# Six-bank count build with 24-step laps, and the first layer-0 aggregation chunk moved into the build loop

A Trainium2 kernel in raw Bass, reviewed for correctness before it was run.

## The reference

~~~python
import numpy as np
import jax
import jax.numpy as jnp
def _softmax(x, axis=-1):
    return jax.nn.softmax(x, axis=axis)
def _gelu(x):
    return jax.nn.gelu(x, approximate=True)
def _silu(x):
    return jax.nn.silu(x)
def _sigmoid(x):
    return jax.nn.sigmoid(x)
def _layernorm(x, axis=-1, eps=1e-05):
    m = jnp.mean(x, axis=axis, keepdims=True)
    v = jnp.var(x, axis=axis, keepdims=True)
    return (x - m) / jnp.sqrt(v + eps)
def _scatter_add(tgt, idx, src, axis=0):
    return tgt.at[idx].add(src)
def _segment_sum(src, seg, n):
    return jax.ops.segment_sum(src, seg, n)
kernel_name = 'mk_gnn_preln_d2_gnn_r32_ab3197'
def setup_inputs(seed: int=0):
    np.random.seed(seed)
    _w = jnp.asarray
    def _rec_inputs():
        import jax
        import jax.numpy as jnp
        _gk = jax.random.key(seed)
        x = -0.0002117 + 1 * jax.random.normal(jax.random.fold_in(_gk, 1), (3125, 256), jnp.float32)
        src = jax.random.randint(jax.random.fold_in(_gk, 2), (50000,), 0, 3125, jnp.int32)
        dst = jax.random.randint(jax.random.fold_in(_gk, 3), (50000,), 0, 3125, jnp.int32)
        _o = jnp.argsort(dst, stable=True)
        src = src[_o]
        dst = dst[_o]
        return (x, src, dst)
    x, src, dst = _rec_inputs()
    def _L0_gnn_setup():
        import jax, jax.numpy as jnp
        import numpy as np
        N_NODES = 3125
        key = jax.random.key(seed)
        k1, k2, k3, k4 = jax.random.split(key, 4)
        feat = jax.random.normal(k1, (N_NODES, 256), dtype=jnp.float32)
        bound = float(np.sqrt(6.0 / (256 + 256)))
        weight1 = jax.random.uniform(k2, (256, 256), dtype=jnp.float32, minval=-bound, maxval=bound)
        src = jax.random.randint(k3, (50000,), 0, N_NODES, dtype=jnp.int64)
        dst = jax.random.randint(k4, (50000,), 0, N_NODES, dtype=jnp.int64)
        return {'feat': feat, 'weight1': weight1, 'src': src, 'dst': dst}
    _L0_gnn_all = _L0_gnn_setup()
    _L0_gnn_in = {k: v for k, v in _L0_gnn_all.items() if k in ('weight1',)}
    del _L0_gnn_all
    def _L1_gnn_setup():
        import jax, jax.numpy as jnp
        import numpy as np
        BN_EPS = 1e-05
        CHANNELS = [256, 512, 1024, 512, 256]
        def _bn(h, gamma, beta):
            m = h.mean(axis=0)
            v = h.var(axis=0)
            return gamma * (h - m) * jax.lax.rsqrt(v + BN_EPS) + beta
        key = jax.random.key(seed)
        N, E = (50000, 25000)
        ks = jax.random.split(key, 16)
        inp = {'x': jax.random.normal(ks[0], (N, CHANNELS[0]), dtype=jnp.float32), 'edge_index': jax.random.randint(ks[1], (2, E), 0, N, dtype=jnp.int32), 'eps': jnp.float32(0.1)}
        for i in range(4):
            cin, cout = (CHANNELS[i], CHANNELS[i + 1])
            inp[f'W{i + 1}'] = jax.random.normal(ks[2 + 3 * i], (cin, cout), dtype=jnp.float32) * (1.0 / np.sqrt(cin))
            inp[f'b{i + 1}'] = jnp.zeros((cout,), dtype=jnp.float32)
            if i < 3:
                inp[f'g{i + 1}'] = jnp.ones((cout,), dtype=jnp.float32)
                inp[f'beta{i + 1}'] = jnp.zeros((cout,), dtype=jnp.float32)
        return inp
    _L1_gnn_all = _L1_gnn_setup()
    _L1_gnn_in = {k: v for k, v in _L1_gnn_all.items() if k in ('eps', 'W1', 'b1', 'g1', 'beta1', 'W2', 'b2', 'g2', 'beta2', 'W3', 'b3', 'g3', 'beta3', 'W4', 'b4')}
    del _L1_gnn_all
    return {'x': x, 'src': src, 'dst': dst, 'L0_gnn_weight1': _L0_gnn_in['weight1'], 'L1_gnn_eps': _L1_gnn_in['eps'], 'L1_gnn_W1': _L1_gnn_in['W1'], 'L1_gnn_b1': _L1_gnn_in['b1'], 'L1_gnn_g1': _L1_gnn_in['g1'], 'L1_gnn_beta1': _L1_gnn_in['beta1'], 'L1_gnn_W2': _L1_gnn_in['W2'], 'L1_gnn_b2': _L1_gnn_in['b2'], 'L1_gnn_g2': _L1_gnn_in['g2'], 'L1_gnn_beta2': _L1_gnn_in['beta2'], 'L1_gnn_W3': _L1_gnn_in['W3'], 'L1_gnn_b3': _L1_gnn_in['b3'], 'L1_gnn_g3': _L1_gnn_in['g3'], 'L1_gnn_beta3': _L1_gnn_in['beta3'], 'L1_gnn_W4': _L1_gnn_in['W4'], 'L1_gnn_b4': _L1_gnn_in['b4']}
def reference(x, src, dst, L0_gnn_weight1, L1_gnn_eps, L1_gnn_W1, L1_gnn_b1, L1_gnn_g1, L1_gnn_beta1, L1_gnn_W2, L1_gnn_b2, L1_gnn_g2, L1_gnn_beta2, L1_gnn_W3, L1_gnn_b3, L1_gnn_g3, L1_gnn_beta3, L1_gnn_W4, L1_gnn_b4):
    import jax
    import jax.numpy as jnp
    def _L0_gnn_ref(feat, weight1, src, dst):
        import jax, jax.numpy as jnp
        import numpy as np
        N_NODES = 3125
        agg = jax.ops.segment_sum(feat[src], dst, num_segments=N_NODES)
        h = (agg + feat) @ weight1
        h = jax.nn.relu(h)
        return h
    def _L1_gnn_ref(x, edge_index, eps, W1, b1, g1, beta1, W2, b2, g2, beta2, W3, b3, g3, beta3, W4, b4):
        import jax, jax.numpy as jnp
        import numpy as np
        BN_EPS = 1e-05
        CHANNELS = [256, 512, 1024, 512, 256]
        def _bn(h, gamma, beta):
            m = h.mean(axis=0)
            v = h.var(axis=0)
            return gamma * (h - m) * jax.lax.rsqrt(v + BN_EPS) + beta
        src, dst = (edge_index[0], edge_index[1])
        agg = jax.ops.segment_sum(x[src], dst, num_segments=x.shape[0])
        h = (1.0 + eps) * x + agg
        h = jax.nn.elu(_bn(h @ W1 + b1, g1, beta1))
        h = jax.nn.elu(_bn(h @ W2 + b2, g2, beta2))
        h = jax.nn.elu(_bn(h @ W3 + b3, g3, beta3))
        return h @ W4 + b4
    edge_index = jnp.stack([src, dst])
    h = jnp.maximum(_layernorm(x, axis=-1), 0.0)
    x = x + _L0_gnn_ref(h, L0_gnn_weight1, src, dst)
    h = jnp.maximum(_layernorm(x, axis=-1), 0.0)
    x = x + _L1_gnn_ref(h, edge_index, L1_gnn_eps, L1_gnn_W1, L1_gnn_b1, L1_gnn_g1, L1_gnn_beta1, L1_gnn_W2, L1_gnn_b2, L1_gnn_g2, L1_gnn_beta2, L1_gnn_W3, L1_gnn_b3, L1_gnn_g3, L1_gnn_beta3, L1_gnn_W4, L1_gnn_b4)
    return x
_drawn_inputs = setup_inputs
def setup_inputs(seed=0):
    import zlib
    import numpy as np
    out = dict(_drawn_inputs(seed))
    spreads = {'L1_gnn_b1': (0.0, 0.8),
     'L1_gnn_g1': (1.0, 0.2),
     'L1_gnn_beta1': (0.0, 0.8),
     'L1_gnn_b2': (0.0, 0.8),
     'L1_gnn_g2': (1.0, 0.2),
     'L1_gnn_beta2': (0.0, 0.8),
     'L1_gnn_b3': (0.0, 0.8),
     'L1_gnn_g3': (1.0, 0.2),
     'L1_gnn_beta3': (0.0, 0.447),
     'L1_gnn_b4': (0.0, 0.378)}
    factors = {}
    for name, (base, spread) in spreads.items():
        noise = np.random.default_rng([zlib.crc32(name.encode()), seed]).standard_normal(out[name].shape)
        drawn = base * np.exp(spread * noise) if base else spread * noise
        out[name] = jnp.asarray(drawn.astype(out[name].dtype))
    for name, factor in factors.items():
        out[name] = (out[name] * factor).astype(out[name].dtype)
    return out
~~~

## The kernel before

This version passed the check below.

Parts that the change does not touch are left out, as marked.

~~~python
import concourse.bass as bass
from concourse import mybir
from contextlib import ExitStack
def gnn_two_layer_program(nc, x, src, dst, W0, eps, W1, b1, g1, be1, W2, b2, g2, be2, W3, b3, g3, be3, W4, b4, out):
    f32, f32r, f16, i32 = mybir.dt.float32, mybir.dt.float32r, mybir.dt.float16, mybir.dt.int32
    ALU, ACT, AX = mybir.AluOpType, mybir.ActivationFunctionType, mybir.AxisListType
    N, D = x.shape
    E = src.shape[0]
    P = 128
    FULL = N // P
    REST = N - FULL * P
    NT = FULL + 1
    CW = 512
    QT = CW // P
    NC = FULL // QT
    TW = 64
    EP = 98
    ET = 4
    ROW = ET * P
    TILES = EP * ET
    EFULL = E // ROW
    ELEFT = E - EFULL * ROW
    WIN = 14
    KEYS = NT * WIN
    AW = 3168
    AW32 = AW // 2
    EDGE_HI = N - 20
    BANKS = 8
    RING = 8
    LN_EARLY = 15
    LN_STEP = 5
    X_READ = 26
    HALF_T = TILES // 2
    SAVE_STEP = 24
    NWIN = (NC * CW + TW) // WIN
    SLOTS = 4
    UNSPLIT = 2.0 ** -11
    SPLIT = 2.0 ** 11
    LN_EPS = BN_EPS = 1e-5
    FAR = 1.0e6
    H1, H2, H3 = W1.shape[1], W2.shape[1], W3.shape[1]
    DK, K1, K2, K3 = D // P, H1 // P, H2 // P, H3 // P
    STATS = NC + 2
    ctx = ExitStack()
    with ctx:
        def sb(stack, name, shape, dt):
            return stack.enter_context(nc.sbuf_tensor(name, shape, dt))
        def sem(name):
            return ctx.enter_context(nc.semaphore(name))
        ident = sb(ctx, "ident", [P, P], f32)
        ident16 = sb(ctx, "ident16", [P, P], f16)
        zero16 = sb(ctx, "zero16", [P, P], f16)
# ... lines 53 to 69 left out
        lohi = sb(ctx, "lohi", [EP, 2, ET], f32)
        flag_f = sb(ctx, "flag_f", [1, 1], f32)
        flag_i = sb(ctx, "flag_i", [1, 1], i32)
        graph = ExitStack()
        counts = sb(graph, "counts", [P, NT, AW], f16)
        feat = sb(graph, "feat", [P, NT, 2 * D], f16)
        build = ExitStack()
        iota_key = sb(build, "iota_key", [P, KEYS], f16)
        iota_b = sb(build, "iota_b", [P, P], f16)
        iota_a = sb(build, "iota_a", [P, NT], f16)
        oh_key = sb(build, "oh_key", [P, RING, KEYS], f16)
        oh_b = sb(build, "oh_b", [P, RING, P], f16)
        oh_carry = sb(build, "oh_carry", [P, RING, NT], f16)
        t_key = sb(build, "t_key", [P, TILES], f32)
        t_b = sb(build, "t_b", [P, TILES], f32)
        t_carry = sb(build, "t_carry", [P, TILES], f32)
        t_a16 = sb(build, "t_a16", [P, TILES], f32)
        t_dst = sb(build, "t_dst", [P, TILES], f32)
        base_i = sb(build, "base_i", [1, TILES + RING], i32)
        seam = sb(build, "seam", [P, NT, WIN], f16)
        diag = sb(build, "diag", [P, P], f32)
        build.close()
        conv = ExitStack()
        xt = sb(conv, "xt", [P, QT, D], f32)
        hp = sb(conv, "hp", [P, QT, D], f32)
        hl = sb(conv, "hl", [P, QT, 2 * D], f16)
        u = sb(conv, "u", [P, DK, CW], f32)
        w1 = sb(conv, "w1", [P, DK, H1], f32)
        conv.close()
        conv1 = ExitStack()
        w1_hi = sb(conv1, "w1_hi", [P, DK, H1], f32r)
        w1_lo = sb(conv1, "w1_lo", [P, DK, H1], f32r)
        u_lo = sb(conv1, "u_lo", [P, DK, CW], f32r)
        u_hi = sb(conv1, "u_hi", [P, DK, CW], f32r)
        conv1.close()
        graph.close()
        dense = ExitStack()
# ... lines 107 to 130 left out
        ps = [ctx.enter_context(nc.psum_tensor(f"ps{i}", [P, CW], f32)) for i in range(8)]
        base_dram = nc.dram_tensor("base_dram", (2, TILES), f32, kind="Internal").ap()
        feat_dram = nc.dram_tensor("feat_dram", (NT * P, 2 * D), f16, kind="Internal").ap()
        x1_dram = nc.dram_tensor("x1_dram", (NT * P, D), f32, kind="Internal").ap()
# ... lines 135 to 138 left out
        XC = 1280
        xs = c32[:, :, XC:XC + D]
        O = WIN
# ... lines 142 to 149 left out
        SRC, DST, AI, BI, AF, BF, DF = range(7)
# ... lines 151 to 201 left out
        POOL_SETUP = 10
        KIN = {2: K1, 3: K2, 4: K3}
        MOUT = {2: K2, 3: K3, 4: QT}
# ... lines 205 to 207 left out
        def _(sp):
# ... lines 209 to 261 left out
            def x1_load(c, b, lead):
                sp.dma_start(x1t[:, b, :, :], tiled["x1"][:, bass.ds(c * QT, QT), :]).then_inc(x1_in[b], 16)
            sp.wait_ge(bn_ready[2], 1)
            x1_load(0, 0, 0)
            x1_load(1, 1, 0)
            with sp.Fori(0, NC // 2 - 1) as j:
                for b in range(2):
                    c = 2 * j + b
                    sp.wait_ge(o_done, QT * (c + 3))
                    sp.dma_start(tiled["out"][:, bass.ds(c * QT, QT), :], ot[:, b, :, :]).then_inc(o_sent[b], 16)
                    x1_load(c + 2, b, 0)
            for b in range(2):
# ... lines 274 to 276 left out
                if b == 0:
                    sp.dma_start(x1t[0:TW, 0, 0, :], x1_dram[FULL * P:FULL * P + TW, :]).then_inc(x1_in[0], 16)
            sp.wait_ge(o_done, QT * (NC + 2) + 1)
            sp.dma_start(out[FULL * P:N, :], ot[0:REST, 0, 0, :]).then_inc(o_sent[0], 16)
            sp.wait_ge(o_sent[0], 16 * (NC // 2 + 2))
            sp.wait_ge(o_sent[1], 16 * (NC // 2 + 1))
        @block.gpsimd
        def _(pool):
            pool.memset(edges_i(SRC), P * NT).then_inc(pads_set, 1)
            pool.memset(edges_i(DST), N - 1).then_inc(pads_set, 1)
            pool.memset(xs[:, FULL, :], 0.0).then_inc(pool_ready, 1)
            pool.memset(ident[:, :], 0.0).then_inc(pool_ready, 1)
            pool.memset(zero16[:, :], 0.0).then_inc(pool_ready, 1)
            pool.iota(iota_key[:, :], [[1, KEYS]], base=0, channel_multiplier=0, allow_small_or_imprecise_dtypes=True).then_inc(pool_ready, 1)
            pool.iota(iota_b[:, :], [[1, P]], base=0, channel_multiplier=0, allow_small_or_imprecise_dtypes=True).then_inc(pool_ready, 1)
            pool.iota(iota_a[:, :], [[WIN, NT]], base=0, channel_multiplier=0, allow_small_or_imprecise_dtypes=True).then_inc(pool_ready, 1)
            pool.wait_ge(pool_ready, 6)
            pool.affine_select(out=ident[:, :], in_=ident[:, :], compare_op=ALU.not_equal, fill=1.0,
                               base=0, pattern=[[-1, P]], channel_multiplier=1).then_inc(pool_ready, 1)
            pool.wait_ge(pool_ready, 7)
            pool.tensor_copy(ident16[:, :], ident[:, :]).then_inc(pool_ready, 1)
            pool.memset(counts[:, :, 0:WIN], 0.0).then_inc(pool_ready, 1)
            pool.memset(counts[:, :, EDGE_HI:AW], 0.0).then_inc(pool_ready, 1)
            pool.wait_ge(eps_in, 32)
            pool.tensor_scalar(epsc[:, 1:2], epsc[:, 0:1], 1.0, None, ALU.add).then_inc(self_step, 1)
            pool.wait_ge(self_step, 1)
            pool.tensor_scalar(diag[:, :], ident[:, :], epsc[:, 1:2], None, ALU.mult).then_inc(self_step, 1)
            pool.wait_ge(self_step, 2)
            pool.tensor_copy(self_hi[:, :], diag[:, :]).then_inc(self_step, 1)
# ... lines 306 to 310 left out
            for g in range(5):
                five = slice(5 * g, 5 * g + 5)
                pool.wait_ge(ln_y, 5 * g + 5)
                pool.tensor_scalar(xs[:, five, :], xs[:, five, :], 0.0, None, ALU.max).then_inc(ln_hi, 1)
                pool.wait_ge(ln_hi, 2 * g + 1)
                pool.tensor_copy(feat[:, five, 0:D], xs[:, five, :]).then_inc(ln_hi, 1)
                pool.wait_ge(ln_hi, 2 * g + 2)
                pool.tensor_tensor(feat[:, five, D:2 * D], xs[:, five, :], feat[:, five, 0:D], ALU.subtract).then_inc(feat_ready, 1)
            pool.wait_ge(consts_in, 16 * 10)
            def add_b4(c, q, p):
# ... lines 321 to 338 left out
        def _(act):
# ... lines 340 to 342 left out
            act.wait_ge(pool_ready, 1)
            act.dma_start(xs[0:REST, FULL, :], x[FULL * P:N, :]).then_inc(x_in[4], 16)
            act.dma_start(w0[:, :, :], W0.rearrange("(k p) n -> p k n", p=P)).then_inc(consts_in, 16)
            with nc.allow_non_contiguous_dma(reason="channel vectors, one value per partition"):
# ... lines 347 to 353 left out
                act.activation(ln_tmp[:, 1, :], ln_tmp[:, 0, :], ACT.Sqrt).then_inc(ln_sd, 1)
            tables = [0]
            def load_table(function):
                act.activation(table[:, tables[0]:tables[0] + 1], ident[:, 0:1], function)
                tables[0] += 1
            act.wait_ge(pool_ready, POOL_SETUP)
            load_table(ACT.Sqrt)
            act.sem_inc(window_out, BANKS)
            act.sem_inc(g_window, 1)
            act.wait_ge(tables_ready, 1)
            slow = act.value_load(flag_i[0:1, 0:1])
            with act.If(slow > 0):
                ln_root()
                with act.Fori(0, NWIN) as w:
                    wait_apart(act, g_used, (w + 1) * TILES + RING)
                    act.activation(counts[:, :, bass.ds(w * WIN, WIN)], ps[0][:, 0:KEYS].rearrange("p (a w) -> p a w", w=WIN),
                                   ACT.Copy).then_inc(g_window, 1)
            with act.Else():
                def copy_loop(start, end):
                    with act.Fori(RING * start, RING * end, RING) as i:
                        for t0 in range(0, RING, 4):
                            _, firsts = nc.values_load_multi_w_load_instructions(
                                base_i[0:1, bass.ds(i + t0, 4)], engines=(mybir.EngineType.Activation,), min_val=0, max_val=N - 1,
                                skip_runtime_bounds_check_because="a dst of the edge list")
                            for t, first in zip(range(t0, t0 + 4), firsts):
                                if t % 2 == 0:
                                    wait_apart(act, counts_done, i + t + 2 + RING)
                                act.wait_ge(window_out, i + t + BANKS - 1)
                                act.activation(counts[:, :, bass.ds(first, WIN)],
                                               ps[t % BANKS][:, 0:KEYS].rearrange("p (a w) -> p a w", w=WIN),
                                               ACT.Copy).then_inc(window_out, 1)
                copy_loop(0, LN_STEP)
                ln_root()
                copy_loop(LN_STEP, SAVE_STEP)
                first = act.value_load(base_i[0:1, 1:2], min_val=0, max_val=N - 1)
                act.wait_ge(window_out, SAVE_STEP * RING + BANKS)
                act.activation(seam[:, :, :], counts[:, :, bass.ds(first, WIN)], ACT.Copy).then_inc(seam_saved, 1)
                copy_loop(SAVE_STEP, TILES // RING)
                first = act.value_load(base_i[0:1, 1:2], min_val=0, max_val=N - 1)
                act.wait_ge(seam_saved, 1)
                act.wait_ge(window_out, TILES + BANKS)
                act.activation(counts[:, :, bass.ds(first, WIN)], seam[:, :, :], ACT.Copy).then_inc(seam_back, 1)
            def sd_relu(c, q, p):
                act.wait_ge(var0, c + 1)
                act.activation(ln_tmp[0:p, 1, 0:q], ln_tmp[0:p, 0, 0:q], ACT.Sqrt).then_inc(sd0, 1)
                act.wait_ge(norm0, c + 1)
                for t in range(q):
                    ins = act.activation(hp[0:p, t, :], xt[0:p, t, :], ACT.Relu, bias=ln_tmp[0:p, 3, t:t + 1], scale=ln_tmp[0:p, 2, t:t + 1])
                ins.then_inc(relu0, 1)
                act.wait_ge(feat_out, 16 * c + 16)
                act.wait_ge(relu0, c + 1)
                act.activation(hl[0:p, 0:q, 0:D], hp[0:p, 0:q, :], ACT.Copy).then_inc(hi0, 1)
            with act.Fori(0, NC) as c:
                sd_relu(c, QT, P)
            sd_relu(NC, 1, TW)
            act.wait_ge(consts_in, 16 * 10)
            act.sem_inc(z_out[1], K1)
            def z1_out(c, w):
                for m in range(K1):
                    wait_apart(act, lin[1], K1 * c + m + 1 + K1)
                    act.activation(z(m, c, w), two(ps[m][:, 0:w], w), ACT.Identity, bias=bias[1][:, m:m + 1]).then_inc(z_out[1], 1)
            with act.Fori(0, NC) as c:
                z1_out(c, CW)
            z1_out(NC, TW)
            def bn_root(l, m):
# ... lines 419 to 422 left out
                if l == 1:
                    for k in range(K1):
                        act.wait_ge(w2_in[k], 16)
                        act.activation(hi_w[2][:, k, :], raw_w[2][:, k, :], ACT.Copy).then_inc(w_hi[2], 1)
                act.wait_ge(bn_ready[l], 1)
            def exp_relu(l, c, w):
# ... lines 429 to 432 left out
            def z_store(l, c, w, ms, bank):
                for m in ms:
                    if m == MOUT[l] - 1:
                        wait_apart(act, act_used[l], KIN[l] * (c + 1) + SLOTS)
                    else:
                        wait_apart(act, prod[l], (MOUT[l] - 1) * c + m + 1)
                    act.activation(z(m, c, w), two(ps[bank + m][:, 0:w], w), ACT.Identity, bias=bias[l][:, m:m + 1]).then_inc(z_out[l], 1)
            HALF = K2 // 2
            bn_root(1, K1)
# ... lines 442 to 469 left out
        def _(dve):
            steps = [0]
            def done(ins):
                steps[0] += 1
                ins.then_inc(dve_step, 1)
                dve.wait_ge(dve_step, steps[0])
            def mark(ins):
                steps[0] += 1
                ins.then_inc(dve_step, 1)
            def sync():
                dve.wait_ge(dve_step, steps[0])
# ... lines 481 to 484 left out
            sync()
            dve.tensor_scalar(edges(AF), edges_i(AI), float(WIN), None, ALU.mult).then_inc(nat_ready, 1)
            dve.tensor_copy(edges(BF), edges_i(BI)).then_inc(nat_ready, 1)
            by_tile = edges(DF).rearrange("p (j e) -> p j e", e=P)
            dve.tensor_reduce(lohi[:, 0, :], by_tile, AX.X, ALU.min).then_inc(lohi_ready, 1)
            dve.tensor_reduce(lohi[:, 1, :], by_tile, AX.X, ALU.max).then_inc(lohi_ready, 1)
            dve.wait_ge(transposed, 3)
            for bank, t in ((0, t_a16), (1, t_b), (2, t_dst)):
# ... lines 493 to 498 left out
                dve.bn_stats(ln_st[:, s, :], xs[:, s, :]).then_inc(ln_stat, 1)
            sync()
            dve.wait_ge(rows_in, 32)
            mark(dve.memset(base_b[:, TILES:TILES + 1], FAR))
            mark(dve.tensor_copy(in_turns(base_i[:, 0:TILES]), in_order(base_b[0:1, 0:TILES])))
            mark(dve.tensor_tensor(in_turns(rel_t), in_turns(t_dst[:, :]), in_order(base_b[:, 0:TILES]), ALU.subtract))
            mark(dve.memset(bad, 0.0))
            sync()
            mark(dve.tensor_tensor(in_turns(nx_t), in_turns(t_dst[:, :]), in_order(base_b[:, 1:TILES + 1]), ALU.is_equal))
            mark(dve.tensor_tensor(t_key[:, :], t_a16[:, :], rel_t, ALU.add))
            sync()
            nxt, here = base_b[0:1, 1:TILES + 1], base_b[0:1, 0:TILES]
            mark(dve.scalar_tensor_tensor(t_carry[:, :], t_a16[:, :], float(WIN), nx_t, op0=ALU.add, op1=ALU.mult))
            mark(dve.tensor_tensor(bad[:, 0, :], high_r, nxt, ALU.is_gt))
            mark(dve.tensor_tensor(bad[:, 1, :], high_r, here, ALU.subtract))
            mark(dve.tensor_tensor(bad[:, 2, 0:TILES - 1], nxt[:, 0:TILES - 1], here[:, 0:TILES - 1], ALU.subtract))
            mark(dve.tensor_scalar(bad[:, 4, 0:1], here[:, 0:1], float(WIN), None, ALU.is_gt))
            mark(dve.tensor_scalar(bad[:, 4, 1:2], here[:, TILES - 1:TILES], float(EDGE_HI - WIN), None, ALU.is_lt))
            x_tile = HALF_T + X_READ * RING // 2
            mark(dve.tensor_scalar(bad[:, 4, 2:3], here[:, x_tile:x_tile + 1], float(2 * XC - WIN), None, ALU.is_gt))
            sync()
            mark(dve.tensor_scalar(t_carry[:, :], t_carry[:, :], float(-WIN), None, ALU.add))
            mark(dve.tensor_scalar(bad[:, 1, :], bad[:, 1, :], float(WIN), None, ALU.is_ge))
            mark(dve.tensor_scalar(bad[:, 3, 0:TILES - 1], bad[:, 2, 0:TILES - 1], float(WIN), None, ALU.is_gt))
            sync()
            done(dve.tensor_scalar(bad[:, 2, 0:TILES - 1], bad[:, 2, 0:TILES - 1], 1.0, None, ALU.is_lt))
            done(dve.tensor_reduce(flag_f[:, :], bad, AX.XY, ALU.add))
            done(dve.tensor_copy(flag_i[:, :], flag_f[:, :]))
            dve.memset(flag_f[:, :], 0.0).then_inc(tables_ready, 1)
            for g in range(5):
                dve.wait_ge(x_in[g], 16)
            def ln_variance():
                dve.wait_ge(ln_stat, NT)
                for s in range(NT):
                    dve.bn_aggr(ln_mv[:, s, :], ln_st[:, s, :]).then_inc(ln_aggr, 1)
                dve.wait_ge(ln_aggr, NT)
                dve.tensor_scalar(ln_tmp[:, 0, :], ln_mv[:, :, 1], LN_EPS, None, ALU.add).then_inc(ln_var, 1)
            def ln_scale_shift():
                dve.wait_ge(ln_sd, 1)
                dve.reciprocal(ln_tmp[:, 2, :], ln_tmp[:, 1, :]).then_inc(ln_inv, 1)
                dve.wait_ge(ln_inv, 1)
                dve.tensor_scalar(ln_tmp[:, 2, :], ln_tmp[:, 2, :], SPLIT, None, ALU.mult).then_inc(ln_inv, 1)
                dve.wait_ge(ln_inv, 2)
                dve.scalar_tensor_tensor(ln_tmp[:, 3, :], ln_mv[:, :, 0], -1.0, ln_tmp[:, 2, :], op0=ALU.mult, op1=ALU.mult).then_inc(ln_norm, 1)
            slow = dve.value_load(flag_i[0:1, 0:1])
            def one_hots(i, half, before, used, ready, carry):
                t0 = 4 * half
                if carry:
                    dve.wait_ge(used, i * RING + t0 + 4)
                else:
                    dve.wait_ge(used, before + i * RING + t0 + 4)
                dve.tensor_tensor(oh_b[:, t0:t0 + 4, :], iota_b[:, :].unsqueeze(1).to_broadcast([P, 4, P]),
                                  t_b[:, bass.ds(i * RING + t0, 4)].unsqueeze(2).to_broadcast([P, 4, P]), ALU.is_equal)
# ... lines 552 to 554 left out
                for t in range(t0, t0 + 4):
                    dve.tensor_scalar(oh_key[:, t, :], iota_key[:, :], t_key[:, bass.ds(i * RING + t, 1)], None, ALU.is_equal).then_inc(ready, 1)
            with dve.If(slow > 0):
                for s in range(LN_EARLY, NT):
                    dve.bn_stats(ln_st[:, s, :], xs[:, s, :]).then_inc(ln_stat, 1)
                ln_variance()
                ln_scale_shift()
                dve.wait_ge(feat_ready, 5)
                GS = 6
                with dve.Fori(0, NWIN) as w:
                    dve.wait_ge(g_used, w * TILES + RING)
                    dve.tensor_scalar(t_carry[:, :], t_dst[:, :], 0.0, None, ALU.is_ge).then_inc(g_step, 1)
                    dve.tensor_tensor(t_key[:, :], t_a16[:, :], t_dst[:, :], ALU.add).then_inc(g_step, 1)
                    dve.wait_ge(g_step, w * GS + 2)
                    dve.scalar_tensor_tensor(t_carry[:, :], t_dst[:, :], float(WIN), t_carry[:, :], op0=ALU.is_lt, op1=ALU.mult).then_inc(g_step, 1)
                    dve.wait_ge(g_step, w * GS + 3)
                    dve.scalar_tensor_tensor(t_key[:, :], t_key[:, :], 1.0, t_carry[:, :], op0=ALU.add, op1=ALU.mult).then_inc(g_step, 1)
                    dve.wait_ge(g_step, w * GS + 4)
                    dve.tensor_scalar(t_key[:, :], t_key[:, :], -1.0, None, ALU.add).then_inc(g_step, 1)
                    dve.tensor_scalar(t_dst[:, :], t_dst[:, :], float(-WIN), None, ALU.add).then_inc(g_step, 1)
                    wait_apart(dve, g_step, w * GS + 6)
                    with dve.Fori(0, TILES // RING) as i:
                        for half in range(2):
                            one_hots(i, half, w * TILES, g_used, g_onehots, False)
            with dve.Else():
                def one_hot_loop(start, end, stats=0):
                    with dve.Fori(start, end) as i:
                        for half in range(2):
# ... lines 583 to 586 left out
                dve.tensor_scalar(oh_b[:, 0, :], iota_b[:, :], t_b[:, TILES - 2:TILES - 1], None, ALU.is_equal)
                dve.tensor_scalar(oh_carry[:, 0, :], iota_a[:, :], t_carry[:, TILES - 2:TILES - 1], None, ALU.is_equal).then_inc(seam_ready, 1)
                dve.wait_ge(seam_used, 1)
                one_hot_loop(0, LN_STEP, stats=(NT - LN_EARLY) // LN_STEP)
# ... lines 591 to 593 left out
                one_hot_loop(LN_STEP + 2, X_READ)
                dve.wait_ge(feat_ready, 5)
                one_hot_loop(X_READ, TILES // RING)
            dve.sem_inc(u_out[0], 2)
# ... lines 598 to 600 left out
            def u_half(l, f, c, w):
                dve.wait_ge(lin[l], (QT if l == 0 else K1) * (c + 1))
                dve.wait_ge(agg[l], 2 * c + f + 1)
                if l == 0:
                    dve.tensor_scalar(u[:, f, 0:w], ps[6 + f][:, 0:w], UNSPLIT, None, ALU.mult).then_inc(u_out[l], 1)
                else:
                    dve.tensor_scalar(u_hi[:, f, 0:w], ps[6 + f][:, 0:w], UNSPLIT, None, ALU.mult).then_inc(u_hi_ready, 1)
                    dve.wait_ge(u_hi_ready, 2 * c + f + 1)
                    dve.scalar_tensor_tensor(u_lo[:, f, 0:w], ps[6 + f][:, 0:w], UNSPLIT, u_hi[:, f, 0:w],
                                             op0=ALU.mult, op1=ALU.subtract).then_inc(u_out[l], 1)
            dve.wait_ge(built, 1)
            dve.wait_ge(self_ready, 1)
            S0 = 4
            def x1_norm(c, q, p):
                dve.wait_ge(x_tile_in, 16 * c + 16)
                for t in range(q):
                    dve.wait_ge(lin[0], QT * c + t + 1 + QT)
                    dve.scalar_tensor_tensor(xt[0:p, t, :], ps[t][0:p, 0:D], 0.0, xt[0:p, t, :], op0=ALU.max, op1=ALU.add).then_inc(x1_done, 1)
                dve.wait_ge(x1_done, QT * c + q + QT)
                for t in range(q):
                    ins = dve.bn_stats(ln_st[0:p, t, :], xt[0:p, t, :])
                ins.then_inc(l0_step, 1)
                wait_apart(dve, l0_step, S0 * c + 1)
                for t in range(q):
# ... lines 625 to 648 left out
            def z_stats(l, c, w, ms, credit):
                for m in ms:
                    dve.wait_ge(z_out[l], credit + len_m[l] * c + m + 1)
                    if w == CW:
                        dve.bn_stats(stats[:, m, bass.ds(c, 1), :], z(m, c, w)).then_inc(stat_done[l], 1)
                    else:
                        tail = z(m, c, w)
# ... lines 656 to 658 left out
            def bn_finish(l, m, credit):
# ... lines 660 to 662 left out
                sync()
                dve.tensor_scalar(bn_tmp[:, 0, 0:m], bn_mv[:, 0:m, 1], BN_EPS, None, ALU.add).then_inc(bn_var[l], 1)
                dve.wait_ge(bn_sd[l], 1)
                done(dve.reciprocal(bn_tmp[:, 2, 0:m], bn_tmp[:, 1, 0:m]))
# ... lines 667 to 682 left out
            def elu(l, c, w, split_weights=False):
                K = KIN[l]
                ring = K3 if l == 4 else SLOTS
                for k in range(K):
# ... lines 687 to 690 left out
                    dve.scalar_tensor_tensor(t_buf[:, k % 2, 0:w], e_buf[:, k % 2, 0:w], 1.0, r_buf[:, k % 2, 0:w],
                                             op0=ALU.min, op1=ALU.add).then_inc(er_used[l], 1)
                    dve.wait_ge(act_used[l], K * c + k + 1)
                    dve.wait_ge(er_used[l], K * c + k + 1 + 2)
                    if l == 4:
                        dve.tensor_scalar(act_in[:, k, 0:w], t_buf[:, k % 2, 0:w], -1.0, None, ALU.add).then_inc(act_ready[l], 1)
                    else:
                        hi = act_hi[:, k % ring, 0:w]
                        dve.tensor_scalar(hi, t_buf[:, k % 2, 0:w], -1.0, None, ALU.add).then_inc(hi_ready[l], 1)
                        dve.wait_ge(hi_ready[l], K * c + k + 1)
                        dve.scalar_tensor_tensor(act_lo[:, k % ring, 0:w], t_buf[:, k % 2, 0:w], -1.0, hi,
# ... lines 702 to 705 left out
            HALF = K2 // 2
# ... lines 707 to 724 left out
            def add_x1(c, b, n, p, q):
                dve.wait_ge(x1_in[b], 16 * n + 16)
                dve.wait_ge(o_sent[b], 16 * n + 16)
                for t in range(q):
# ... lines 729 to 732 left out
                    else:
                        dve.wait_ge(prod[4], (QT - 1) * c + t + 1)
                    dve.tensor_tensor(ot[0:p, b, t, :], ps[4 * b + t][0:p, 0:D], x1t[0:p, b, t, :], ALU.add).then_inc(o_done, 1)
            elu(4, 0, CW)
            with dve.Fori(0, NC // 2 - 1) as j:
# ... lines 738 to 740 left out
            elu(4, NC - 1, CW)
            add_x1(NC - 2, 0, NC // 2 - 1, P, QT)
            elu(4, NC, TW)
            add_x1(NC - 1, 1, NC // 2 - 1, P, QT)
            add_x1(NC, 0, NC // 2, TW, 1)
        @block.tensor
        def _(pe):
            pe.wait_ge(pool_ready, POOL_SETUP)
            pe.wait_ge(nat_ready, 2)
            pe.wait_ge(lohi_ready, 2)
            for bank, row in ((0, AF), (1, BF), (2, DF)):
                for j in range(ET):
                    ins = pe.transpose(ps[bank][:, j * EP:(j + 1) * EP], edges(row)[:, j * P:(j + 1) * P], ident[0:EP, 0:EP])
                ins.then_inc(transposed, 1)
            pe.sem_inc(counts_done, RING)
            pe.sem_inc(g_used, RING)
            pe.wait_ge(tables_ready, 1)
            slow = pe.value_load(flag_i[0:1, 0:1])
            def open_bank(bank):
                pe.matmul(ps[bank][:, 0:KEYS], zero16[:, :], iota_key[:, :], start=True, stop=False, skip_group_check=True)
            with pe.If(slow > 0):
                with pe.Fori(0, NWIN) as w:
                    pe.wait_ge(g_window, w + 1)
                    open_bank(0)
                    with pe.Fori(0, TILES // RING) as i:
                        for t in range(RING):
                            pe.wait_ge(g_onehots, w * TILES + i * RING + t + 1)
                            pe.matmul(ps[0][:, 0:KEYS], oh_b[:, t, :], oh_key[:, t, :], start=False, stop=True,
                                      skip_group_check=True).then_inc(g_used, 1)
                pe.wait_ge(g_window, NWIN + 1)
            with pe.Else():
                open_bank(0)
                open_bank(1)
                pe.wait_ge(seam_ready, 1)
                pe.matmul(ps[1][:, 0:KEYS:WIN], oh_b[:, 0, :], oh_carry[:, 0, :], start=False, stop=True,
                          skip_group_check=True).then_inc(seam_used, 1)
                with pe.Fori(0, TILES, RING) as i:
                    for t in range(RING):
                        if t % 2 == 0:
                            pe.wait_ge(onehots, i + t + 2)
                            pe.wait_ge(window_out, i + t + 4)
                        pe.matmul(ps[t % BANKS][:, 0:KEYS], oh_b[:, t, :], oh_key[:, t, :], start=False, stop=True,
                                  skip_group_check=True)
                        ins = pe.matmul(ps[(t + 2) % BANKS][:, 0:KEYS:WIN], oh_b[:, t, :], oh_carry[:, t, :], start=True, stop=False,
                                        skip_group_check=True)
                        if t % 2 == 1:
                            ins.then_inc(counts_done, 2)
                pe.wait_ge(window_out, TILES + BANKS)
                pe.wait_ge(seam_back, 1)
            flat = feat[:, :, :].rearrange("p t d -> p (t d)")
            def aggregate(l, f, c, w, first=False):
                acc = ps[6 + f]
                pe.wait_ge(u_out[l], 2 * c + 1 + f)
                if w == CW:
                    cols = bass.ds(c * CW, CW)
                else:
                    cols = slice(NC * CW, NC * CW + TW)
                own = {0: ((0, ident16), (1, ident16)), 1: ((0, self_hi), (0, self_lo), (1, self_hi))}[l]
                for s in range(NT):
                    if first and l == 1 and s % 6 == 0:
                        pe.wait_ge(feat_in[s // 6], 16)
                    if first and l == 0 and s % 5 == 0:
                        pe.wait_ge(feat_ready, s // 5 + 1)
                    for part in range(2):
                        pe.matmul(acc[:, 0:w], feat[:, s, part * D + f * P:part * D + f * P + P], counts[:, s, cols],
                                  start=(s == 0 and part == 0), stop=False, skip_group_check=True)
                if w == CW:
                    for q in range(QT):
                        for part, o in own:
                            ins = pe.matmul(acc[:, q * P:(q + 1) * P], flat[:, bass.ds((c * QT + q) * 2 * D + part * D + f * P, P)],
                                            o[:, :], start=False, stop=True, skip_group_check=True)
                else:
                    for part, o in own:
                        ins = pe.matmul(acc[:, 0:w], feat[:, FULL, part * D + f * P:part * D + f * P + P], o[:, 0:w],
                                        start=False, stop=True, skip_group_check=True)
                ins.then_inc(agg[l], 1)
            def linear0(c, w):
                pe.wait_ge(u_out[0], 2 * c + 4)
                for q in range(max(1, w // P)):
                    p = min(P, w)
                    pe.wait_ge(x1_done, QT * c + q + 1)
                    for k in range(DK):
                        ins = pe.matmul(ps[q][0:p, 0:D], u[:, k, q * P:q * P + p], w0[:, k, :], start=(k == 0), stop=(k == DK - 1))
                    ins.then_inc(lin[0], 1)
            def linear1(c, w):
                pe.wait_ge(u_out[1], 2 * c + 4)
                for m in range(K1):
                    pe.wait_ge(z_out[1], K1 * c + m + 1)
                    for k in range(DK):
                        for n, (wt, a) in enumerate(((w1_hi, u_hi), (w1_hi, u_lo), (w1_lo, u_hi))):
                            ins = pe.matmul(ps[m][:, 0:w], wt[:, k, m * P:(m + 1) * P], a[:, k, 0:w],
                                            start=(k == 0 and n == 0), stop=(k == DK - 1 and n == 2))
                    ins.then_inc(lin[1], 1)
            pe.sem_inc(built, 2)
            pe.sem_inc(lin[0], QT)
            pe.sem_inc(lin[1], K1)
            pe.wait_ge(consts_in, 16 * 10)
            for l, linear in ((0, linear0), (1, linear1)):
                if l == 1:
                    pe.wait_ge(self_ready, 1)
                aggregate(l, 0, 0, CW, first=True)
                aggregate(l, 1, 0, CW)
                if l == 1:
                    pe.wait_ge(w1_lo_ready, 1)
                with pe.Fori(1, NC) as c:
                    aggregate(l, 0, c, CW)
                    linear(c - 1, CW)
                    aggregate(l, 1, c, CW)
                aggregate(l, 0, NC, TW)
                linear(NC - 1, CW)
                aggregate(l, 1, NC, TW)
                linear(NC, TW)
            def dense_chunk(l, c, w, ms, bank, first=False):
                K, M = KIN[l], MOUT[l]
                for k in range(K):
                    if first:
                        pe.wait_ge(w_lo[l], k + 1)
                    pe.wait_ge(act_ready[l], K * c + k + 1)
                    for m in ms:
                        if k == 0:
                            pe.wait_ge(z_out[l], M * c + m + 1)
                        cols = slice(m * P, (m + 1) * P)
# ... lines 863 to 865 left out
                        if m == M - 1:
                            ins.then_inc(act_used[l], 1)
                        elif k == K - 1:
                            ins.then_inc(prod[l], 1)
            def out_chunk(c, w, b, n):
                K = K3
                q_n, p = max(1, w // P), min(P, w)
                for k in range(K):
                    pe.wait_ge(act_ready[4], K * c + k + 1)
                    for q in range(q_n):
# ... lines 876 to 878 left out
                        if q == q_n - 1:
                            ins.then_inc(act_used[4], 1)
                        elif k == K - 1:
                            ins.then_inc(prod[4], 1)
            for l in (2, 3, 4):
                pe.sem_inc(act_used[l], SLOTS)
# ... lines 885 to 903 left out
_INS = ['x', 'src', 'dst', 'L0_gnn_weight1', 'L1_gnn_eps', 'L1_gnn_W1', 'L1_gnn_b1', 'L1_gnn_g1', 'L1_gnn_beta1',
        'L1_gnn_W2', 'L1_gnn_b2', 'L1_gnn_g2', 'L1_gnn_beta2', 'L1_gnn_W3', 'L1_gnn_b3', 'L1_gnn_g3', 'L1_gnn_beta3',
        'L1_gnn_W4', 'L1_gnn_b4']
def kernel(**inputs):
# ... lines 908 to 913 left out
    for name in _INS:
        a = _np.ascontiguousarray(inputs[name])
        arrays[f"in_{name}_dram"] = a
        args.append(nc.dram_tensor(f"in_{name}_dram", a.shape, _mybir.dt.from_np(a.dtype), kind="ExternalInput").ap())
    args.append(nc.dram_tensor("out_0_dram", inputs["x"].shape, _mybir.dt.float32, kind="ExternalOutput").ap())
# ... lines 919 to 922 left out
~~~

## The change

The counts build now rotates through six PSUM banks instead of eight, which leaves `ps[6]` and `ps[7]` free. TensorE uses them to aggregate chunk 0 of layer 0 while the rest of the counts matrix is still being built. A lap of 24 steps keeps bank and one-hot ring indices static. From lap 9 on, one source block is added for each feature half after every eight steps. A new term in `bad` sends the kernel to the slow path if columns 0 to 511 would not be final by then.

~~~diff
--- before.py
+++ after.py
@@ -24,15 +24,18 @@
     KEYS = NT * WIN
     AW = 3168
     AW32 = AW // 2
     EDGE_HI = N - 20
-    BANKS = 8
+    BANKS = 6
     RING = 8
     LN_EARLY = 15
+    LAP = 24
+    LAPS = TILES // LAP
+    EARLY_AGG = 9
     LN_STEP = 5
     X_READ = 26
     HALF_T = TILES // 2
-    SAVE_STEP = 24
+    SAVE_STEP = 8
     NWIN = (NC * CW + TW) // WIN
     SLOTS = 4
     UNSPLIT = 2.0 ** -11
     SPLIT = 2.0 ** 11
@@ -84,9 +87,9 @@
         t_b = sb(build, "t_b", [P, TILES], f32)
         t_carry = sb(build, "t_carry", [P, TILES], f32)
         t_a16 = sb(build, "t_a16", [P, TILES], f32)
         t_dst = sb(build, "t_dst", [P, TILES], f32)
-        base_i = sb(build, "base_i", [1, TILES + RING], i32)
+        base_i = sb(build, "base_i", [1, TILES + LAP], i32)
         seam = sb(build, "seam", [P, NT, WIN], f16)
         diag = sb(build, "diag", [P, P], f32)
         build.close()
         conv = ExitStack()
@@ -368,28 +371,31 @@
                     wait_apart(act, g_used, (w + 1) * TILES + RING)
                     act.activation(counts[:, :, bass.ds(w * WIN, WIN)], ps[0][:, 0:KEYS].rearrange("p (a w) -> p a w", w=WIN),
                                    ACT.Copy).then_inc(g_window, 1)
             with act.Else():
+                def copy_windows(i, count):
+                    for t0 in range(0, count, 4):
+                        _, firsts = nc.values_load_multi_w_load_instructions(
+                            base_i[0:1, bass.ds(i + t0, 4)], engines=(mybir.EngineType.Activation,), min_val=0, max_val=N - 1,
+                            skip_runtime_bounds_check_because="a dst of the edge list")
+                        for t, first in zip(range(t0, t0 + 4), firsts):
+                            if t % 2 == 0:
+                                wait_apart(act, counts_done, i + t + 2 + RING)
+                            act.wait_ge(window_out, i + t + BANKS - 1)
+                            act.activation(counts[:, :, bass.ds(first, WIN)],
+                                           ps[t % BANKS][:, 0:KEYS].rearrange("p (a w) -> p a w", w=WIN),
+                                           ACT.Copy).then_inc(window_out, 1)
                 def copy_loop(start, end):
-                    with act.Fori(RING * start, RING * end, RING) as i:
-                        for t0 in range(0, RING, 4):
-                            _, firsts = nc.values_load_multi_w_load_instructions(
-                                base_i[0:1, bass.ds(i + t0, 4)], engines=(mybir.EngineType.Activation,), min_val=0, max_val=N - 1,
-                                skip_runtime_bounds_check_because="a dst of the edge list")
-                            for t, first in zip(range(t0, t0 + 4), firsts):
-                                if t % 2 == 0:
-                                    wait_apart(act, counts_done, i + t + 2 + RING)
-                                act.wait_ge(window_out, i + t + BANKS - 1)
-                                act.activation(counts[:, :, bass.ds(first, WIN)],
-                                               ps[t % BANKS][:, 0:KEYS].rearrange("p (a w) -> p a w", w=WIN),
-                                               ACT.Copy).then_inc(window_out, 1)
-                copy_loop(0, LN_STEP)
+                    with act.Fori(LAP * start, LAP * end, LAP) as i:
+                        copy_windows(i, LAP)
+                copy_loop(0, 2)
                 ln_root()
-                copy_loop(LN_STEP, SAVE_STEP)
+                copy_loop(2, SAVE_STEP)
                 first = act.value_load(base_i[0:1, 1:2], min_val=0, max_val=N - 1)
-                act.wait_ge(window_out, SAVE_STEP * RING + BANKS)
+                act.wait_ge(window_out, SAVE_STEP * LAP + BANKS)
                 act.activation(seam[:, :, :], counts[:, :, bass.ds(first, WIN)], ACT.Copy).then_inc(seam_saved, 1)
-                copy_loop(SAVE_STEP, TILES // RING)
+                copy_loop(SAVE_STEP, LAPS)
+                copy_windows(LAPS * LAP, TILES - LAPS * LAP)
                 first = act.value_load(base_i[0:1, 1:2], min_val=0, max_val=N - 1)
                 act.wait_ge(seam_saved, 1)
                 act.wait_ge(window_out, TILES + BANKS)
                 act.activation(counts[:, :, bass.ds(first, WIN)], seam[:, :, :], ACT.Copy).then_inc(seam_back, 1)
@@ -513,8 +519,10 @@
             mark(dve.tensor_tensor(bad[:, 1, :], high_r, here, ALU.subtract))
             mark(dve.tensor_tensor(bad[:, 2, 0:TILES - 1], nxt[:, 0:TILES - 1], here[:, 0:TILES - 1], ALU.subtract))
             mark(dve.tensor_scalar(bad[:, 4, 0:1], here[:, 0:1], float(WIN), None, ALU.is_gt))
             mark(dve.tensor_scalar(bad[:, 4, 1:2], here[:, TILES - 1:TILES], float(EDGE_HI - WIN), None, ALU.is_lt))
+            agg_tile = EARLY_AGG * LAP // 2 - 1
+            mark(dve.tensor_scalar(bad[:, 4, 3:4], here[:, agg_tile:agg_tile + 1], float(CW), None, ALU.is_lt))
             x_tile = HALF_T + X_READ * RING // 2
             mark(dve.tensor_scalar(bad[:, 4, 2:3], here[:, x_tile:x_tile + 1], float(2 * XC - WIN), None, ALU.is_gt))
             sync()
             mark(dve.tensor_scalar(t_carry[:, :], t_carry[:, :], float(-WIN), None, ALU.add))
@@ -755,8 +763,29 @@
             pe.sem_inc(counts_done, RING)
             pe.sem_inc(g_used, RING)
             pe.wait_ge(tables_ready, 1)
             slow = pe.value_load(flag_i[0:1, 0:1])
+            flat = feat[:, :, :].rearrange("p t d -> p (t d)")
+            flat_counts = counts[:, :, :].rearrange("p t c -> p (t c)")
+            def add_source(f, s, c, w=CW):
+                for part in range(2):
+                    pe.matmul(ps[6 + f][:, 0:w], flat[:, bass.ds(s * 2 * D + part * D + f * P, P)], flat_counts[:, bass.ds(s * AW + c * CW, w)],
+                              start=(isinstance(s, int) and s == 0 and part == 0), stop=False, skip_group_check=True)
+            def add_own(l, f, c, w):
+                own = {0: ((0, ident16), (1, ident16)), 1: ((0, self_hi), (0, self_lo), (1, self_hi))}[l]
+                for q in range(max(1, w // P)):
+                    p = min(P, w)
+                    for part, o in own:
+                        ins = pe.matmul(ps[6 + f][:, q * P:q * P + p], flat[:, bass.ds((c * QT + q) * 2 * D + part * D + f * P, P)],
+                                        o[:, 0:p], start=False, stop=True, skip_group_check=True)
+                return ins
+            def aggregate(l, f, c, w, first=False):
+                pe.wait_ge(u_out[l], 2 * c + 1 + f)
+                for s in range(NT):
+                    if first and l == 1 and s % 6 == 0:
+                        pe.wait_ge(feat_in[s // 6], 16)
+                    add_source(f, s, c, w)
+                add_own(l, f, c, w).then_inc(agg[l], 1)
             def open_bank(bank):
                 pe.matmul(ps[bank][:, 0:KEYS], zero16[:, :], iota_key[:, :], start=True, stop=False, skip_group_check=True)
             with pe.If(slow > 0):
                 with pe.Fori(0, NWIN) as w:
@@ -767,54 +796,50 @@
                             pe.wait_ge(g_onehots, w * TILES + i * RING + t + 1)
                             pe.matmul(ps[0][:, 0:KEYS], oh_b[:, t, :], oh_key[:, t, :], start=False, stop=True,
                                       skip_group_check=True).then_inc(g_used, 1)
                 pe.wait_ge(g_window, NWIN + 1)
+                pe.wait_ge(feat_ready, 5)
+                for f in range(2):
+                    for s in range(NT):
+                        add_source(f, s, 0)
+                    add_own(0, f, 0, CW).then_inc(agg[0], 1)
             with pe.Else():
                 open_bank(0)
                 open_bank(1)
                 pe.wait_ge(seam_ready, 1)
                 pe.matmul(ps[1][:, 0:KEYS:WIN], oh_b[:, 0, :], oh_carry[:, 0, :], start=False, stop=True,
                           skip_group_check=True).then_inc(seam_used, 1)
-                with pe.Fori(0, TILES, RING) as i:
-                    for t in range(RING):
+                def count_tiles(i, t0, count):
+                    for t in range(t0, t0 + count):
                         if t % 2 == 0:
                             pe.wait_ge(onehots, i + t + 2)
                             pe.wait_ge(window_out, i + t + 4)
-                        pe.matmul(ps[t % BANKS][:, 0:KEYS], oh_b[:, t, :], oh_key[:, t, :], start=False, stop=True,
+                        slot = t % RING
+                        pe.matmul(ps[t % BANKS][:, 0:KEYS], oh_b[:, slot, :], oh_key[:, slot, :], start=False, stop=True,
                                   skip_group_check=True)
-                        ins = pe.matmul(ps[(t + 2) % BANKS][:, 0:KEYS:WIN], oh_b[:, t, :], oh_carry[:, t, :], start=True, stop=False,
+                        ins = pe.matmul(ps[(t + 2) % BANKS][:, 0:KEYS:WIN], oh_b[:, slot, :], oh_carry[:, slot, :], start=True, stop=False,
                                         skip_group_check=True)
                         if t % 2 == 1:
                             ins.then_inc(counts_done, 2)
+                with pe.Fori(0, EARLY_AGG * LAP, LAP) as i:
+                    count_tiles(i, 0, LAP)
+                pe.wait_ge(feat_ready, 5)
+                pe.wait_ge(window_out, EARLY_AGG * LAP + 4)
+                for f in range(2):
+                    add_source(f, 0, 0)
+                S1 = LAP // RING
+                with pe.Fori(EARLY_AGG * S1, LAPS * S1, S1) as v:
+                    for n in range(S1):
+                        count_tiles(v * RING, n * RING, RING)
+                        for f in range(2):
+                            add_source(f, v - (EARLY_AGG * S1 - 1) + n, 0)
+                count_tiles(LAPS * LAP, 0, TILES - LAPS * LAP)
+                for f in range(2):
+                    for s in range((LAPS - EARLY_AGG) * S1 + 1, NT):
+                        add_source(f, s, 0)
+                    add_own(0, f, 0, CW).then_inc(agg[0], 1)
                 pe.wait_ge(window_out, TILES + BANKS)
                 pe.wait_ge(seam_back, 1)
-            flat = feat[:, :, :].rearrange("p t d -> p (t d)")
-            def aggregate(l, f, c, w, first=False):
-                acc = ps[6 + f]
-                pe.wait_ge(u_out[l], 2 * c + 1 + f)
-                if w == CW:
-                    cols = bass.ds(c * CW, CW)
-                else:
-                    cols = slice(NC * CW, NC * CW + TW)
-                own = {0: ((0, ident16), (1, ident16)), 1: ((0, self_hi), (0, self_lo), (1, self_hi))}[l]
-                for s in range(NT):
-                    if first and l == 1 and s % 6 == 0:
-                        pe.wait_ge(feat_in[s // 6], 16)
-                    if first and l == 0 and s % 5 == 0:
-                        pe.wait_ge(feat_ready, s // 5 + 1)
-                    for part in range(2):
-                        pe.matmul(acc[:, 0:w], feat[:, s, part * D + f * P:part * D + f * P + P], counts[:, s, cols],
-                                  start=(s == 0 and part == 0), stop=False, skip_group_check=True)
-                if w == CW:
-                    for q in range(QT):
-                        for part, o in own:
-                            ins = pe.matmul(acc[:, q * P:(q + 1) * P], flat[:, bass.ds((c * QT + q) * 2 * D + part * D + f * P, P)],
-                                            o[:, :], start=False, stop=True, skip_group_check=True)
-                else:
-                    for part, o in own:
-                        ins = pe.matmul(acc[:, 0:w], feat[:, FULL, part * D + f * P:part * D + f * P + P], o[:, 0:w],
-                                        start=False, stop=True, skip_group_check=True)
-                ins.then_inc(agg[l], 1)
             def linear0(c, w):
                 pe.wait_ge(u_out[0], 2 * c + 4)
                 for q in range(max(1, w // P)):
                     p = min(P, w)
@@ -837,11 +862,11 @@
             pe.wait_ge(consts_in, 16 * 10)
             for l, linear in ((0, linear0), (1, linear1)):
                 if l == 1:
                     pe.wait_ge(self_ready, 1)
-                aggregate(l, 0, 0, CW, first=True)
-                aggregate(l, 1, 0, CW)
                 if l == 1:
+                    aggregate(l, 0, 0, CW, first=True)
+                    aggregate(l, 1, 0, CW)
                     pe.wait_ge(w1_lo_ready, 1)
                 with pe.Fori(1, NC) as c:
                     aggregate(l, 0, c, CW)
                     linear(c - 1, CW)
~~~

## The check

The check is the build for the chip, then a run in the instruction-level simulator with its race detector on. The run must end, and the outputs must be finite and agree with the reference within bounds. The ways it can end:

A. it passes
B. a data race: two accesses to the same memory (SBUF, PSUM or DRAM) that nothing orders, a PSUM bank conflict among them
C. a semaphore race: a wait that different increments can meet, or an increment or clear that is not ordered with a wait and can change what the wait sees
D. deadlock or hang: instructions wait on each other for ever, whether the build finds the cycle, the simulator stops, or the run times out
E. NaN or inf turns up in an output or on the way
F. wrong values: finite, but they differ from the reference by more than the check allows
G. a read of memory that was never written or still holds another tile's data, or an access out of bounds
H. the build refuses the kernel: no space, an operand or instruction that the hardware rules do not allow, or a check of the builder such as low-precision accumulation
I. the chip stops the program with an error

## The review, before the run

Constants: TILES = 392, LAP = 24, LAPS = 16 with a tail of 8, EARLY_AGG = 9, S1 = 3. Even steps take tiles of the first half and odd steps tiles of the second.

**Bank rotation.** 24 is a multiple of 6 and of 8, so `t % BANKS` and `slot = t % RING` agree with the global step in every lap. The tail starts at 384, also a multiple of both.
- `window_out` starts at 6. At an even step t, `pe.wait_ge(window_out, i + t + 4)` means copies 0 to t-3 are done.
- The pair at t writes banks t to t+3 mod 6. The last earlier users of t+2 and t+3 are copies t-4 and t-3, both finished.
- ScalarE can then be reading only t-2 and t-1, which are the other two banks. No collision, with no bank to spare.
- `act.wait_ge(window_out, i + t + BANKS - 1)` still orders copy t after copy t-2.

**has_written bits.** The carry matmul has `start=True`, so it clears its bank. The main matmul then adds on carry columns and overwrites the rest, as the Trainium skill's PSUM page describes. `ps[6+f]` gets `start=True` only at integer s = 0, part 0, over all 512 columns. Count matmuls never touch those banks, so the open group survives the interleaving.

**Early read of counts.** This place deserves the least trust.
- The wait `EARLY_AGG * LAP + 4` = 220 means 214 copies, steps 0 to 213, so first-half tiles 0 to 106 are stored.
- The new flag tests `here[107] < 512`. With monotone bases, every later window starts at column 512 or beyond. For these inputs tile 107 starts near 856.
- Second-half windows and the `seam` restore lie near 1562 and above. ScalarE writes and TensorE reads are therefore disjoint.
- Pool's zero fill of columns 0 to 13 is covered by `pool_ready` 10. `feat_ready` 5 covers all of `feat`.

**Source coverage.** Block 0 is added first. v = 27, 30, ..., 45 gives s = v - 26 + n = 1 to 21, and the last loop adds 22 to 24. Every block is added once, in the old order, and `add_own` follows.

**Semaphores.**
- `agg[0]` gets two increments for chunk 0 in either branch, f = 0 first. This matches `2 * c + f + 1`.
- The next write of `ps[6]` waits for `u_out[0]` ≥ 3, so for `u_half(0, 0, 0)`.
- Chunk 0 no longer waits on `u_out[0]`, but nobody reads banks 6 and 7 before it.
- `counts_done` still rises by 2 per pair.

**Deadlock.** `ln_root` now follows 48 copies instead of 40. The visible `one_hot_loop(LN_STEP + 2, X_READ)` implies 56 steps are offered before VectorE waits on `ln_sd`, which is enough. VectorE's `feat_ready` wait at step 208 depends on Pool, not on TensorE's aggregation. At 216 steps TensorE needs 214 copies, and ScalarE can finish 216.

**Seam and tail.** SAVE_STEP * LAP = 192, as before. Laps cover 0 to 383, and `copy_windows` covers 384 to 391.

**Reuse of the build area.** `built` still follows `window_out` = 398 and `seam_back`. `base_i` grows by 64 bytes. The build total, about 19.8 KB, stays below the 20,480 bytes of `conv`, so no extra space is needed. Entries past 391 are never loaded.

**Refactored `aggregate`.** For chunk NC, the columns are 3072 to 3135 of 3168 and the own block is 24 with p = 64, as before. Later chunks use the same operands through flattened views.

**Builder risk.** The early matmuls give both operands a register offset. That offset contains a negative constant, and the ScalarE body holds 24 loaded values. If registers or bounds were handled strictly, the build could refuse. The true ranges are in bounds: s stays at most 23 even for v = 47.

**Numerics.** The summation order and dtypes are unchanged.

Chances: A 0.73, B 0.07, C 0.02, D 0.05, E 0.01, F 0.03, G 0.02, H 0.06, I 0.01.

Forecast: A.

## The result

The version passed the check.

## Which parts matter

Each of these was run through the same check:

- the change without its part at lines 372 to 517 (from `def copy_loop(start, end):`) of the kernel before: failed with a data race ("PsumBankConflict: PSUM bank conflict (core 0): Activation READ(ps0) and the earlier PE WRITE(ps0) both use PSUM bank 0, partitions 0-31, and nothing orders them: the earlier instruction is PE instruction #37 and engine Activation is only synchronized with PE instructions through #35. Two engines may not access one 2048-byte PSUM bank within the same 32-partition quadrant at the same time, reads included and whether or not their bytes overlap (here partitions 0-127 on PE and 0-127 on Activation): the bank is one single-ported RAM per partition and the har")
- the change without its part at lines 788 to 844 (from `pe.wait_ge(window_out, TILES + BANKS)`) of the kernel before: deadlocked ("DeadlockException: Deadlock detected! / simulate(): machine quiescent with 17 timeline(s) still parked — deadlock: /   core 0 I-219: parked on SemWait { wait: SyncWait { sync_type: semaphore, id: 127, ant_name: Some("ln_norm"), wait_mode: sem_ge_imm, wait_value: Some(1), wait_reg: None }, receive_overhead_ns: 35 }")

## Why

**Bank rotation on two engines.** TensorE and ScalarE never exchange a bank number. Each computes `ps[t % BANKS]` from its own loop index, so each follows the global step only where a trip starts at a multiple of the six banks. LAP = 24 is a multiple of 6 banks and of 8 one-hot slots, and the tail starts at 384, also a multiple of both.

The first left-out run decides this. It put back the ScalarE loop with trips of RING = 8 while BANKS stayed 6. On its second trip, step 8 has t = 0 and reads `ps[0]`, where TensorE has put step 8 in `ps[2]`. That copy waits for `counts_done` ≥ 8 + 0 + 2 + 8 = 18, which covers steps 0 to 9. Step 10's carry matmul writes `ps[(10 + 2) % 6]`, which is `ps[0]`.

The message fits. Counting only transposes and matmuls from one (12 transposes, two `open_bank`, one seam matmul), step 9's carry is #35 and step 10's carry is #37. The numbering rule itself is not printed.

**Six banks leave none spare.** At an even step t, `pe.wait_ge(window_out, i + t + 4)` with a seed of 6 means copies 0 to t-3 are done. The pair writes banks t to t+3 modulo 6. ScalarE can be reading only t-2 or t-1, the other two banks. Lowering that wait by one would leave copy t-3, in bank t+3, unordered with the carry of step t+1 (not run).

**Counts read while they are still being written.** `pe.wait_ge(window_out, EARLY_AGG * LAP + 4)` is 220. It covers 214 copies, so first-half tiles 0 to 106. The new `bad` term tests tile 107: 9 · 24 / 2 − 1. If its base is below 512, the kernel takes the slow path. Otherwise later windows lie outside columns 0 to 511, given the existing order test. An index of 108 would leave tile 107's window unguarded (not run).

**The open group in `ps[6]` and `ps[7]`.** Only integer s = 0, part 0 carries `start=True`, and no count matmul reaches those banks. The Fori adds s = 1 to 21 (v = 27 to 45 in steps of 3, minus 26, plus n), and the tail adds 22 to 24. Each source is added once. `add_own` then raises `agg[0]` for f = 0 and f = 1, as `dve.wait_ge(agg[l], 2 * c + f + 1)` expects, and layer 0's old calls are gone.

**Progress.** In the second left-out run, the diff shows `count_tiles` still defined but its calls gone.
- On ScalarE, `copy_loop(0, 2)` stands before `ln_root()`. Its first copy waits for `counts_done` ≥ 10, and the value stays at its seed of 8.
- On VectorE, `ln_scale_shift` waits for `ln_sd` first and raises `ln_norm` last. In the printed lines `ln_sd` is raised once, by the Sqrt that appears to belong to `ln_root`. VectorE probably stops sooner: the second trip of its first one-hot loop appears to wait for `counts_done` ≥ 12 (lines 583 to 586 are left out).
- Instruction I-219, whose engine is not printed, waits for `ln_norm` ≥ 1. It therefore waits for VectorE, which waits, directly or through ScalarE, for TensorE's tiles.

VectorE's wait on `ln_sd` also bounds the number of laps before `ln_root()`. 48 copies before `ln_root()` fit within the 56 steps that `one_hot_loop(LN_STEP + 2, X_READ)` implies were offered earlier. A `copy_loop(0, 3)` would need 72 and probably block (not run; lines 591 to 593 are left out).

**Not settled.** No run removes the `bad` term alone, changes a wait by one, or is shown taking the slow path. For random sorted `dst`, tile 107 starts near 856, so the fast path is expected, but the branch taken in the passing run is not printed. The first left-out range also appears to take in the new `bad` term, so that run says nothing about the term separately. No timing is shown.

## On a chip

No chip run is shown, so neither the speed gain nor the slow branch on real data is established. By the Trainium skill's PSUM page, two engines in one bank and quadrant at once raise an error and mostly give wrong data, so the six-bank rotation rests on the bank indices and the `window_out` and `counts_done` waits in the code.

## The review in hindsight

The review forecast A and was right. The deciding step was working the rotation as numbers on both sides: "24 is a multiple of 6 and of 8, so `t % BANKS` and `slot = t % RING` agree with the global step in every lap", followed by "No collision, with no bank to spare". The first left-out run broke that agreement and hit a bank conflict.

Its deadlock paragraph worked the link from the copies through `ln_root` to VectorE's wait on `ln_sd`. The second left-out run stalled with a wait on `ln_norm`, which lies behind that link, though VectorE may have stopped there before reaching it. It rightly took the 56 offered steps as implied by a visible loop bound.

It named the early read of `counts` as the place of least trust and closed it with the 214 copies and tile 107. That argument is sound by reading, but neither left-out run isolates it. The remaining doubt about register offsets in the builder was fair, and the build accepted them.

## What to carry to other kernels

When the number of rotating PSUM banks changes, check on every engine that computes the bank as `ps[t % BANKS]` from its own loop index that each unrolled trip starts at a whole multiple of that number, because only there does the bank follow the global step. Then take the banks being written and the banks possibly still being read at one step, from the actual wait values, and check that they are disjoint. When a stage is moved to after a different number of loop steps, count how many steps its partner can supply before it waits for that stage.
